# Reordering of the expert accumulation on the vector engine in the FFN phase, and separate DMA semaphores for weight chunks and decay rows in the attention phase

A Trainium2 kernel in raw Bass, reviewed for correctness before it was run.

## The reference

~~~python
import numpy as np
import jax
import jax.numpy as jnp
def _softmax(x, axis=-1):
    return jax.nn.softmax(x, axis=axis)
def _gelu(x):
    return jax.nn.gelu(x, approximate=True)
def _silu(x):
    return jax.nn.silu(x)
def _sigmoid(x):
    return jax.nn.sigmoid(x)
def _layernorm(x, axis=-1, eps=1e-05):
    m = jnp.mean(x, axis=axis, keepdims=True)
    v = jnp.var(x, axis=axis, keepdims=True)
    return (x - m) / jnp.sqrt(v + eps)
def _scatter_add(tgt, idx, src, axis=0):
    return tgt.at[idx].add(src)
def _segment_sum(src, seg, n):
    return jax.ops.segment_sum(src, seg, n)
kernel_name = 'mk_recurrent_d1_jaxref_r8_1e04d5'
def setup_inputs(seed: int=0):
    np.random.seed(seed)
    _w = jnp.asarray
    def _L0_attn_setup():
        import jax, jax.numpy as jnp
        import numpy as np
        HIDDEN = 256
        NKH, NVH, HD, K = (16, 32, 128, 4)
        KDIM = NKH * HD
        VDIM = NVH * HD
        CONV = 2 * KDIM + VDIM
        EXP = NVH // NKH
        def _l2norm(a):
            n = jnp.sqrt(jnp.sum(a * a, axis=-1, keepdims=True))
            return a / jnp.maximum(n, 1e-12)
        def _reference_tuple_inner(x, W_qkv, W_z, W_b, W_a, conv_w, dt_bias, A_log, norm_w, W_out):
            B, T, _ = x.shape
            qkv = jnp.einsum('bth,ch->btc', x, W_qkv)
            z = jnp.einsum('bth,vh->btv', x, W_z)
            b_raw = jnp.einsum('bth,nh->btn', x, W_b)
            a_raw = jnp.einsum('bth,nh->btn', x, W_a)
            qkv_t = jnp.swapaxes(qkv, 1, 2)
            padded = jnp.concatenate([jnp.zeros((B, CONV, K - 1), x.dtype), qkv_t], axis=2)
            w = conv_w[:, 0, :]
            conv = sum((w[None, :, j:j + 1] * padded[:, :, j:j + T] for j in range(K)))
            conv = jax.nn.silu(conv)
            new_conv_buf = padded[..., T:]
            qkvc = jnp.swapaxes(conv, 1, 2)
            q = qkvc[..., :KDIM].reshape(B, T, NKH, HD)
            kk = qkvc[..., KDIM:2 * KDIM].reshape(B, T, NKH, HD)
            v = qkvc[..., 2 * KDIM:].reshape(B, T, NVH, HD)
            q = jnp.repeat(q, EXP, axis=2)
            kk = jnp.repeat(kk, EXP, axis=2)
            q = _l2norm(q)
            kk = _l2norm(kk)
            beta = jax.nn.sigmoid(b_raw)
            g = -jnp.exp(A_log) * jax.nn.softplus(a_raw + dt_bias)
            decay = jnp.exp(g)
            state0 = jnp.zeros((B, NVH, HD, HD), x.dtype)
            tm = lambda a: jnp.moveaxis(a, 1, 0)
            def step(state, inp):
                q_t, k_t, v_t, b_t, d_t = inp
                state = state * d_t[..., None, None]
                Sk = jnp.einsum('bhi,bhij->bhj', k_t, state)
                delta = (v_t - Sk) * b_t[..., None]
                state = state + jnp.einsum('bhi,bhj->bhij', k_t, delta)
                o = jnp.einsum('bhi,bhij->bhj', q_t, state)
                return (state, o)
            state, o = jax.lax.scan(step, state0, (tm(q), tm(kk), tm(v), tm(beta), tm(decay)))
            o = jnp.moveaxis(o, 0, 1)
            zz = z.reshape(B, T, NVH, HD)
            y = o * jax.nn.silu(zz)
            y = y * jax.lax.rsqrt(jnp.mean(y * y, axis=-1, keepdims=True) + 1e-06) * norm_w
            out = jnp.einsum('btv,ov->bto', y.reshape(B, T, VDIM), W_out)
            return (out, state, new_conv_buf)
        key = jax.random.key(seed)
        ks = jax.random.split(key, 8)
        s = 0.02
        B, T = (2, 256)
        return {'x': jax.random.normal(ks[0], (B, T, HIDDEN), jnp.float32), 'W_qkv': jax.random.normal(ks[1], (CONV, HIDDEN), jnp.float32) * s, 'W_z': jax.random.normal(ks[2], (VDIM, HIDDEN), jnp.float32) * s, 'W_b': jax.random.normal(ks[3], (NVH, HIDDEN), jnp.float32) * s, 'W_a': jax.random.normal(ks[4], (NVH, HIDDEN), jnp.float32) * s, 'conv_w': jax.random.normal(ks[5], (CONV, 1, K), jnp.float32) * 0.1, 'dt_bias': jnp.ones((NVH,), jnp.float32), 'A_log': jnp.zeros((NVH,), jnp.float32), 'norm_w': jnp.ones((HD,), jnp.float32), 'W_out': jax.random.normal(ks[6], (HIDDEN, VDIM), jnp.float32) * s}
    _L0_attn_in = _L0_attn_setup()
    def _L0_ffn_setup():
        import jax, jax.numpy as jnp
        import numpy as np
        TOP_K = 2
        def _gelu(v):
            return jax.nn.gelu(v, approximate=False)
        key = jax.random.key(seed)
        ks = jax.random.split(key, 7)
        B, T, D, I, E = (2, 256, 256, 1024, 8)
        s = 0.02
        return {'x': jax.random.normal(ks[0], (B, T, D), jnp.float32), 'rw1': jax.random.normal(ks[1], (D, D // 2), jnp.float32) * s, 'rw2': jax.random.normal(ks[2], (D // 2, E), jnp.float32) * s, 'w1': jax.random.normal(ks[3], (E, D, I), jnp.float32) * s, 'b1': jax.random.normal(ks[4], (E, I), jnp.float32) * s, 'w2': jax.random.normal(ks[5], (E, I, D), jnp.float32) * s, 'b2': jax.random.normal(ks[6], (E, D), jnp.float32) * s}
    _L0_ffn_in = _L0_ffn_setup()
    _d = {'L0_attn_x': _L0_attn_in['x'], 'L0_attn_W_qkv': _L0_attn_in['W_qkv'], 'L0_attn_W_z': _L0_attn_in['W_z'], 'L0_attn_W_b': _L0_attn_in['W_b'], 'L0_attn_W_a': _L0_attn_in['W_a'], 'L0_attn_conv_w': _L0_attn_in['conv_w'], 'L0_attn_dt_bias': _L0_attn_in['dt_bias'], 'L0_attn_A_log': _L0_attn_in['A_log'], 'L0_attn_norm_w': _L0_attn_in['norm_w'], 'L0_attn_W_out': _L0_attn_in['W_out'], 'L0_ffn_rw1': _L0_ffn_in['rw1'], 'L0_ffn_rw2': _L0_ffn_in['rw2'], 'L0_ffn_w1': _L0_ffn_in['w1'], 'L0_ffn_b1': _L0_ffn_in['b1'], 'L0_ffn_w2': _L0_ffn_in['w2'], 'L0_ffn_b2': _L0_ffn_in['b2']}
    _x0 = _d['L0_attn_x']
    _d['L0_attn_x'] = jax.random.normal(jax.random.fold_in(jax.random.key(seed), 1), (8, 256, 256), dtype=_x0.dtype)
    del _x0
    return _d
def reference(L0_attn_x, L0_attn_W_qkv, L0_attn_W_z, L0_attn_W_b, L0_attn_W_a, L0_attn_conv_w, L0_attn_dt_bias, L0_attn_A_log, L0_attn_norm_w, L0_attn_W_out, L0_ffn_rw1, L0_ffn_rw2, L0_ffn_w1, L0_ffn_b1, L0_ffn_w2, L0_ffn_b2):
    def _L0_attn_ref(x, W_qkv, W_z, W_b, W_a, conv_w, dt_bias, A_log, norm_w, W_out):
        import jax, jax.numpy as jnp
        import numpy as np
        HIDDEN = 256
        NKH, NVH, HD, K = (16, 32, 128, 4)
        KDIM = NKH * HD
        VDIM = NVH * HD
        CONV = 2 * KDIM + VDIM
        EXP = NVH // NKH
        def _l2norm(a):
            n = jnp.sqrt(jnp.sum(a * a, axis=-1, keepdims=True))
            return a / jnp.maximum(n, 1e-12)
        def _reference_tuple_inner(x, W_qkv, W_z, W_b, W_a, conv_w, dt_bias, A_log, norm_w, W_out):
            B, T, _ = x.shape
            qkv = jnp.einsum('bth,ch->btc', x, W_qkv)
            z = jnp.einsum('bth,vh->btv', x, W_z)
            b_raw = jnp.einsum('bth,nh->btn', x, W_b)
            a_raw = jnp.einsum('bth,nh->btn', x, W_a)
            qkv_t = jnp.swapaxes(qkv, 1, 2)
            padded = jnp.concatenate([jnp.zeros((B, CONV, K - 1), x.dtype), qkv_t], axis=2)
            w = conv_w[:, 0, :]
            conv = sum((w[None, :, j:j + 1] * padded[:, :, j:j + T] for j in range(K)))
            conv = jax.nn.silu(conv)
            new_conv_buf = padded[..., T:]
            qkvc = jnp.swapaxes(conv, 1, 2)
            q = qkvc[..., :KDIM].reshape(B, T, NKH, HD)
            kk = qkvc[..., KDIM:2 * KDIM].reshape(B, T, NKH, HD)
            v = qkvc[..., 2 * KDIM:].reshape(B, T, NVH, HD)
            q = jnp.repeat(q, EXP, axis=2)
            kk = jnp.repeat(kk, EXP, axis=2)
            q = _l2norm(q)
            kk = _l2norm(kk)
            beta = jax.nn.sigmoid(b_raw)
            g = -jnp.exp(A_log) * jax.nn.softplus(a_raw + dt_bias)
            decay = jnp.exp(g)
            state0 = jnp.zeros((B, NVH, HD, HD), x.dtype)
            tm = lambda a: jnp.moveaxis(a, 1, 0)
            def step(state, inp):
                q_t, k_t, v_t, b_t, d_t = inp
                state = state * d_t[..., None, None]
                Sk = jnp.einsum('bhi,bhij->bhj', k_t, state)
                delta = (v_t - Sk) * b_t[..., None]
                state = state + jnp.einsum('bhi,bhj->bhij', k_t, delta)
                o = jnp.einsum('bhi,bhij->bhj', q_t, state)
                return (state, o)
            state, o = jax.lax.scan(step, state0, (tm(q), tm(kk), tm(v), tm(beta), tm(decay)))
            o = jnp.moveaxis(o, 0, 1)
            zz = z.reshape(B, T, NVH, HD)
            y = o * jax.nn.silu(zz)
            y = y * jax.lax.rsqrt(jnp.mean(y * y, axis=-1, keepdims=True) + 1e-06) * norm_w
            out = jnp.einsum('btv,ov->bto', y.reshape(B, T, VDIM), W_out)
            return (out, state, new_conv_buf)
        return _reference_tuple_inner(x, W_qkv, W_z, W_b, W_a, conv_w, dt_bias, A_log, norm_w, W_out)[0]
    def _L0_ffn_ref(x, rw1, rw2, w1, b1, w2, b2):
        import jax, jax.numpy as jnp
        import numpy as np
        TOP_K = 2
        def _gelu(v):
            return jax.nn.gelu(v, approximate=False)
        logits = _gelu(x @ rw1) @ rw2
        probs = jax.nn.softmax(logits, axis=-1)
        wgt, idx = jax.lax.top_k(probs, TOP_K)
        E = w1.shape[0]
        out = jnp.zeros_like(x)
        for e in range(E):
            Ye = _gelu(x @ w1[e] + b1[e]) @ w2[e] + b2[e]
            Ce = _gelu(b1[e]) @ w2[e] + b2[e]
            for k in range(TOP_K):
                mask = idx[..., k] == e
                active = jnp.any(mask).astype(x.dtype)
                term = jnp.where(mask[..., None], Ye, Ce)
                out = out + active * wgt[..., k:k + 1] * term
        return out
    x = L0_attn_x
    xn = _layernorm(x, axis=-1)
    s = _L0_attn_ref(xn, L0_attn_W_qkv, L0_attn_W_z, L0_attn_W_b, L0_attn_W_a, L0_attn_conv_w, L0_attn_dt_bias, L0_attn_A_log, L0_attn_norm_w, L0_attn_W_out)
    g = _silu(_L0_ffn_ref(xn, L0_ffn_rw1, L0_ffn_rw2, L0_ffn_w1, L0_ffn_b1, L0_ffn_w2, L0_ffn_b2))
    x = x + s * g
    return x
_drawn_inputs = setup_inputs
def setup_inputs(seed=0):
    import zlib
    import numpy as np
    out = dict(_drawn_inputs(seed))
    spreads = {'L0_attn_dt_bias': (1.0, 0.6), 'L0_attn_A_log': (0.0, 0.8), 'L0_attn_norm_w': (1.0, 0.6)}
    factors = {'L0_attn_W_qkv': 8.0,
     'L0_attn_W_z': 8.0,
     'L0_attn_W_b': 8.0,
     'L0_attn_W_a': 8.0,
     'L0_attn_conv_w': 8.0,
     'L0_attn_W_out': 8.0,
     'L0_ffn_rw1': 8.0,
     'L0_ffn_rw2': 8.0,
     'L0_ffn_w1': 8.0,
     'L0_ffn_b1': 8.0,
     'L0_ffn_w2': 8.0,
     'L0_ffn_b2': 8.0}
    for name, (base, spread) in spreads.items():
        noise = np.random.default_rng([zlib.crc32(name.encode()), seed]).standard_normal(out[name].shape)
        drawn = base * np.exp(spread * noise) if base else spread * noise
        out[name] = jnp.asarray(drawn.astype(out[name].dtype))
    for name, factor in factors.items():
        out[name] = (out[name] * factor).astype(out[name].dtype)
    return out
~~~

## The kernel before

This version deadlocked:

~~~text
DeadlockException: Deadlock detected!
simulate(): machine quiescent with 17 timeline(s) still parked — deadlock:
  core 0 I-1801: parked on DeviceAcquire { device: Engine { engine: PE, component: WAIT_STAGE }, role: OTHER, parts: DeviceParts { mask: 65535, mode: 0 } }
  core 0 I-1801: parked on SemWait { wait: SyncWait { sync_type: semaphore, id: 123, ant_name: Some("hidden_gelu"), wait_mode: sem_ge_reg, wait_value: None, wait_reg: Some("PE_tmp_1798") }, receive_overhead_ns: 29 }
  core 0 I-1802: parked on DeviceAcquire { device: Engine { engine: PE, component: WAIT_STAGE }, role: OTHER, parts: DeviceParts { mask: 65535, mode: 0 } }
  core 0 I-1803: parked on DeviceAcquire { device: Engine { engine: PE, component: WAIT_STAGE }, role: OTHER, parts: DeviceParts { mask: 65535, mode: 0 } }
  core 0 I-1804: parked on DeviceAcquire { device: Engine { engine: PE, component: WAIT_STAGE }, role: OTHER, parts: DeviceParts { mask: 65535, mode: 0 } }
  core 0 I-1805: parked on DeviceAcquire { device: Engine { engine: PE, component: WAIT_STAGE }, role: OTHER, parts: DeviceParts { mask: 65535, mode: 0 } }
  core 0 I-1806: parked on DeviceAcquire { device: Engine { engine: PE, component: WAIT_STAGE }, role: OTHER, parts: DeviceParts { mask: 65535, mode: 0 } }
  core 0 I-1808: parked on DeviceAcquire { device: Engine { engine: PE, component: WAIT_STAGE }, role: OTHER, parts: DeviceParts { mask: 65535, mode: 0 } }
[cut]
~~~

Parts that the change does not touch are left out, as marked.

~~~python
from contextlib import ExitStack
import numpy as np
import concourse.bass as bass
from concourse import mybir
F32 = mybir.dt.float32
F16 = mybir.dt.float16
ALU = mybir.AluOpType
ACT = mybir.ActivationFunctionType
AX_X = mybir.AxisListType.X
ds = bass.ds
P = 128
H = 256
KH = H // P
T = 256
NE = 8
I = 1024
IC = I // P
G = 512
NLEV = 7
FW = KH * 768
OW = 2 * H
FCH = FW // 8
OCH = OW // 8
LAG = 0
def setup_phase(nc, ctx, A, S, NB, NHK):
    NT = NB * 2
    N = NB * T
    NG = N // G
    NV = 2 * NHK
    W2 = 64
    with ExitStack() as c:
        def sb(name, shape, dt=F32):
            return c.enter_context(nc.sbuf_tensor(name, shape, dt))
        def sem(name):
            return c.enter_context(nc.semaphore(name))
# ... lines 36 to 89 left out
        pt = [c.enter_context(nc.psum_tensor(f"tr{i}", [P, 2, KH, P], F32)) for i in range(2)]
        pab = [c.enter_context(nc.psum_tensor(f"ab_ps{i}", [P, G], F32)) for i in range(2)]
        plg = c.enter_context(nc.psum_tensor("lg_ps", [P, NT, NE], F32))
        pgt = c.enter_context(nc.psum_tensor("gt_ps", [P, 2, 8, W2], F32))
        pct = c.enter_context(nc.psum_tensor("ct_ps", [P, 512], F32))
        xs, xh, xl, ident, ident4 = S["xs"], S["xh"], S["xl"], S["ident"], S["ident4"]
        NSMALL = 13
        block = c.enter_context(nc.Block())
        @block.sync
        def _(sp):
            for t in range(0, NT, 4):
                k = min(4, NT - t)
                sp.dma_start(xs[:, t:t + k, :], A["x"].rearrange("(n p) h -> p n h", p=P)[:, t:t + k, :]).then_inc(s_x, 16)
            for dst, src in ((wab, "wab"), (rw1, "rw1"), (rw2, "rw2"), (dtb, "dtb"), (alog, "alog"),
                             (ident, "ident"), (ident4, "ident4"), (S["inj"], "inj"), (S["nmask32"], "nmask"),
                             (S["cw"], "cw"), (S["nw"], "nw"), (S["b1"], "b1"), (rank, "rank")):
                sp.dma_start(dst[:], A[src]).then_inc(s_c, 16)
            sp.wait_ge(s_v, 16)
            sp.dma_start(A["dscr"], dcut[0:NV, :]).then_inc(s_st, 16)
            sp.wait_ge(s_st, 16)
        @block.gpsimd
        def _(pool):
# ... lines 112 to 145 left out
        def _(dve):
# ... lines 147 to 178 left out
            dve.wait_ge(s_abc, NG)
            step(v.tensor_scalar(zrow[:], ab[0:32, :], dtb[:, 0:1], None, ALU.add))
            dve.wait_ge(s_a, 6)
            step(v.tensor_scalar(erow[32:64, :], erow[32:64, :], 1.0, None, ALU.add))
            step(v.reciprocal(gb[32:64, :], erow[32:64, :]))
            step(v.tensor_scalar(nega[:], expa[:], -1.0, None, ALU.mult))
            step(v.scalar_tensor_tensor(drow[:], zrow[:], 0.0, drow[:], ALU.max, ALU.add))
            dve.wait_ge(s_a, 7)
            first = lambda a: a[:].rearrange("p (n t) -> p n t", t=P)[:, :, 0:1]
# ... lines 188 to 190 left out
            step(v.memset(first(dcut), 0.0))
            step(v.tensor_tensor_scan(gb[0:32, :], dcut[:], zrow[:], 0.0, ALU.mult, ALU.add))
            step(v.memset(cnt[:], 0.0))
            step(v.memset(S["accf"][:], 0.0))
# ... lines 195 to 206 left out
            dve.wait_ge(s_a, 8)
            step(v.tensor_reduce(red[:], t0[:], AX_X, ALU.add))
            step(v.reciprocal(red[:], red[:]))
            step(v.tensor_tensor(pr[:], t0[:], bc(red), ALU.mult))
            for m, w in ((m0, w0), (m1, w1)):
# ... lines 212 to 216 left out
                if m is m0:
                    step(v.scalar_tensor_tensor(pr[:], m[:], -4.0, pr[:], ALU.mult, ALU.add))
            step(v.tensor_reduce(cnt[:, 0:NE], m0[:].rearrange("p n e -> p e n"), AX_X, ALU.add))
            step(v.tensor_reduce(cnt[:, NE:2 * NE], m1[:].rearrange("p n e -> p e n"), AX_X, ALU.add))
            step(v.tensor_tensor(m0[:], m0[:], bc(w0), ALU.mult))
            step(v.tensor_tensor(m1[:], m1[:], bc(w1), ALU.mult))
            step(v.tensor_tensor(S["gate"][:], m0[:], m1[:], ALU.add))
            dve.wait_ge(s_cnt, 1)
            step(v.tensor_scalar(actv[:], pct[:, 0:2 * NE], 0.0, None, ALU.is_gt))
# ... lines 226 to 228 left out
            step(v.tensor_tensor(m1[:], act1, bc(w1), ALU.mult))
            step(v.tensor_tensor(S["gc"][:, :, 0:NE], m0[:], m1[:], ALU.add))
            v.tensor_tensor(S["gc"][:, :, NE:2 * NE], S["gc"][:, :, 0:NE], S["gate"][:], ALU.subtract).then_inc(s_ct, 1)
        @block.tensor
# ... lines 233 to 272 left out
def ffn_phase(nc, A, S, NB, NHK):
    NT, N = NB * 2, NB * T
    NG = N // G
    TG = G // P
    W1 = KH * I
    WX = W1 + IC * H
    NJ = NE * NG
    xh, xl, accf = S["xh"], S["xl"], S["accf"]
    gate = S["gate"][:].rearrange("p n e -> p (n e)")
    with ExitStack() as c:
        def sb(name, shape, dt=F32):
            return c.enter_context(nc.sbuf_tensor(name, shape, dt))
        def sem(name):
            return c.enter_context(nc.semaphore(name))
# ... lines 287 to 298 left out
        hid_ps = [c.enter_context(nc.psum_tensor(f"hid_ps{i}", [P, G], F32)) for i in range(2)]
        out_ps = c.enter_context(nc.psum_tensor("ffn_ps", [P, 2 * TG * H], F32))
        cg_ps = c.enter_context(nc.psum_tensor("cg_ps", [P, 512], F32))
        tail_ps = c.enter_context(nc.psum_tensor("tail_ps", [P, 512], F32))
# ... lines 303 to 320 left out
        s_sg = sem("gate_silu")
        block = c.enter_context(nc.Block())
        NTL = NT // 4
        @block.sync
        def _(sp):
            sp.dma_start(tail_r[0:NE, :], A["b2"]).then_inc(s_b2, 16)
            sp.dma_start(raw[:], A["wffn"][0]).then_inc(s_raw, 16)
            with sp.Fori(1, NE) as e:
                sp.wait_ge(s_split, e * 2)
                sp.dma_start(raw[:], A["wffn"][ds(e, 1)].rearrange("e p n -> (e p) n")).then_inc(s_raw, 16)
            with sp.Fori(0, NE) as e:
                sp.wait_ge(s_cgc, e + 2)
                sp.dma_start(A["cgscr"][ds(e, 1), :], cg[:, ds(e * H, H)]).then_inc(s_cgd, 16)
            sp.wait_ge(s_cgd, 16 * NE)
            sp.dma_start(tail_r[NE:2 * NE, :], A["cgscr"]).then_inc(s_b2, 16)
            sp.wait_ge(s_b2, 32)
        @block.gpsimd
        def _(pool):
# ... lines 339 to 363 left out
                        if k == 0:
                            act.wait_ge(s_out, e * NG + g + 1)
                        act.wait_ge(s_g32, n + 3)
                        nc.scalar.copy(gh[:, ds(g % 2 * (IC * G) + k * G, G)], g32[k % 2][:]).then_inc(s_gh, 1)
            for i in range(NT // 2):
                act.wait_ge(s_toa, i + 1)
                nc.scalar.activation(accf[:, 2 * i:2 * i + 2, :], accf[:, 2 * i:2 * i + 2, :], ACT.Silu).then_inc(s_sg, 1)
        @block.vector
        def _(dve):
            dve.sem_inc(s_gl, 2)
            dve.sem_inc(s_acc, 2)
            dve.sem_inc(s_cgc, 1)
            dve.wait_ge(s_gb, 2)
            nc.vector.tensor_tensor(gb1l[:], gb1[:], gb1h[:], ALU.subtract).then_inc(s_gbl, 1)
            def add(e, g):
                dve.wait_ge(s_out, e * NG + g + 3)
                dve.wait_ge(s_acc, e * NG + g + 2)
                for t in range(TG):
                    dst = accf[:].rearrange("p n h -> p (n h)")[:, ds(g * (TG * H) + t * H, H)]
                    last = nc.vector.scalar_tensor_tensor(
                        dst, out_ps[:, ds(g % 2 * (TG * H) + t * H, H)], gate[:, ds(e + g * (TG * NE) + t * NE, 1)],
                        dst, ALU.mult, ALU.add)
                last.then_inc(s_acc, 1)
            def low(e, g, k):
                dve.wait_ge(s_gh, e * (NG * IC) + g * IC + (k + 1))
                part = ds(g % 2 * (IC * G) + k * G, G)
                nc.vector.tensor_tensor(gl[:, part], g32[k % 2][:], gh[:, part], ALU.subtract).then_inc(s_gl, 1)
            with dve.Fori(0, NE) as e:
                for k in range(IC):
                    low(e, 0, k)
                with dve.Fori(1, NG) as g:
                    for k in range(IC):
                        low(e, g, k)
                        if k == 2:
                            add(e, g - 1)
                add(e, NG - 1)
                dve.wait_ge(s_cg, e + 1)
                nc.vector.tensor_copy(cg[:, ds(e * H, H)], cg_ps[0:1, 0:H]).then_inc(s_cgc, 1)
            for q in range(NTL):
                dve.wait_ge(s_tl, q + 1)
                nc.vector.tensor_copy(tail_l[:, q * 512:(q + 1) * 512], tail_ps[0:2 * NE, :]).then_inc(s_tlc, 1)
            dve.wait_ge(s_acc, NE * NG + 2)
            for i in range(NT // 2):
                dve.wait_ge(s_to, i + 1)
                nc.vector.tensor_tensor(accf[:, 2 * i:2 * i + 2, :].rearrange("p t h -> p (t h)"),
                                        accf[:, 2 * i:2 * i + 2, :].rearrange("p t h -> p (t h)"),
                                        hid_ps[i % 2][:], ALU.add).then_inc(s_toa, 1)
            dve.wait_ge(s_sg, NT // 2)
        @block.tensor
        def _(pe):
            pe.sem_inc(s_out, 2)
            def hidden(e, g, k):
                pe.wait_ge(s_g32, e * (NG * IC) + g * IC + (k + 1))
                for m, (w, x) in enumerate(((wh, xh), (wl, xh), (wh, xl))):
                    for kk in range(KH):
                        last = nc.tensor.matmul(hid_ps[k % 2][:], w[:, ds((e % 2) * WX + kk * I + k * P, P)],
                                                x[:, kk, ds(g * G, G)],
                                                start=(m == 0 and kk == 0), stop=(m == 2 and kk == KH - 1))
                last.then_inc(s_hid, 1)
            def product(e, g, k):
                pe.wait_ge(s_gl, e * (NG * IC) + g * IC + (k + 3))
                if k == 0:
                    pe.wait_ge(s_acc, e * NG + g + 1)
                for t in range(TG):
                    for m, (x, w) in enumerate(((gh, wh), (gh, wl), (gl, wh))):
                        last = nc.tensor.matmul(out_ps[:, ds(g % 2 * (TG * H) + t * H, H)],
                                                x[:, ds(g % 2 * (IC * G) + (k * G + t * P), P)],
                                                w[:, ds((e % 2) * WX + W1 + k * H, H)],
# ... lines 432 to 468 left out
def attention_phase(nc, A, S, NB, NHK):
    NT = NB * 2
    NJ = NB * NHK
# ... lines 472 to 474 left out
    with ExitStack() as c:
        def sb(name, shape, dt=F32):
            return c.enter_context(nc.sbuf_tensor(name, shape, dt))
# ... lines 478 to 480 left out
        def sem(name, owner):
            s = c.enter_context(nc.semaphore(name))
# ... lines 483 to 519 left out
        XX = ring("X_XT", [P, 4, 2, P], F16)
        nP = sb("neg_P", [P, 4, P], F16)
        XF = ring("XT_final", [P, 4, P], F16)
        Rh = sb("R_hi", [P, 2, P], F16)
        R1 = sb("R1", [P, 2, P])
        Dh = ring("D_hi", [P, 2, P], F16)
        rh = sb("residual", [P, 2, P], F16)
        Dl = ring("D_lo", [P, 2, P], F16)
        Sh = sb("S_hi", [P, 2, P], F16)
        Sl = sb("S_lo", [P, 2, P], F16)
        QS = sb("q_state", [P, 2, P])
        o1 = sb("o_chunk1", [P, 2, P])
        y = sb("y", [P, 2, 2, P])
        ysq = sb("y_sq", [P, 4, P])
        yss = sb("y_ss", [P, 4])
        yr = sb("y_rms", [P, 4])
        yn = sb("y_unit", [P, 4, P])
        yh = sb("y_hi", [P, 4, P], F16)
        yl = sb("y_lo", [P, 4, P], F16)
        yT = sb("yT", [P, 2, 4, P], F16)
        def bank(name, shape, dt=F32):
            return c.enter_context(nc.psum_tensor(name, shape, dt))
        b_qk = bank("b_qk", [P, 512])
        b_v = bank("b_v", [P, 512])
        b_z = bank("b_z", [P, 512])
        b_P = bank("b_P", [P, 512])
        b_X = bank("b_X", [P, 4, 2, P])
        b_s = bank("b_s", [P, 512])
        b_o = bank("b_o", [P, 512])
        b_qk4 = b_qk[:].rearrange("p (u t) -> p u t", u=4)
        b_v4 = b_v[:].rearrange("p (u t) -> p u t", u=4)
        b_qk16 = b_qk[:].bitcast(F16).rearrange("p (n t) -> p n t", t=P)
        b_s16 = b_s[:].bitcast(F16).rearrange("p (n t) -> p n t", t=P)
        b_s4 = b_s[:].rearrange("p (u t) -> p u t", u=4)
        b_o4 = b_o[:].rearrange("p (c v t) -> p c v t", c=2, v=2)
        b_P4 = b_P[:].rearrange("p (u t) -> p u t", u=4)
        s_wld = c.enter_context(nc.semaphore("weight_chunk_loaded"))
        s_dbc = c.enter_context(nc.semaphore("decay_rows_loaded"))
        s_done = c.enter_context(nc.semaphore("output_stored"))
        s_pz = c.enter_context(nc.semaphore("padding_zeroed"))
        s_ssum = c.enter_context(nc.semaphore("ssq_summed"))
        s_ysum = c.enter_context(nc.semaphore("y_ss_summed"))
        s_mul = c.enter_context(nc.semaphore("branches_multiplied"))
        s_wf = sem("front_weights_split", "pool")
        s_wo = sem("out_weights_split", "pool")
        s_wt = sem("weight_step", "pool")
        s_rn = sem("rnorm_ready", "pool")
        s_E1 = sem("E_incl_ready", "pool")
        s_Eb = sem("E_strict_beta_ready", "pool")
        s_E1b = sem("E_incl_beta_ready", "pool")
        s_kws = sem("k_weighted_step", "pool")
        s_kw = sem("k_weighted_ready", "pool")
        s_Al = sem("A_lo_ready", "pool")
        s_Ml = sem("M_lo_ready", "pool")
        s_yr = sem("y_rms_ready", "pool")
        s_rqk = sem("qk_raw_in_psum", "pe")
        s_rv = sem("v_raw_in_psum", "pe")
        s_z = sem("z_in_psum", "pe")
        s_tqk = sem("qk_tok_in_psum", "pe")
        s_tv = sem("v_tok_in_psum", "pe")
        s_T = sem("qkT_in_psum", "pe")
        s_kk = sem("kk_qk_in_psum", "pe")
        s_P = sem("inv_P_in_psum", "pe")
        s_Z = sem("inv_X_in_psum", "pe")
        s_d0 = sem("first_solve_in_psum", "pe")
        s_rs = sem("residual_in_psum", "pe")
        s_dd = sem("correction_in_psum", "pe")
        s_o = sem("o_in_psum", "pe")
        s_S = sem("state_in_psum", "pe")
        s_KQ = sem("k_q_state_in_psum", "pe")
        s_yT = sem("yT_in_psum", "pe")
# ... lines 591 to 611 left out
        s_cv = sem("conv_v_ready", "dve")
        s_ssq = sem("ssq_ready", "dve")
        s_qkn = sem("qk_unit_ready", "dve")
        s_qkl = sem("qk_lo_ready", "dve")
        s_qkT = sem("qkT_ready", "dve")
        s_g = sem("gates_ready", "dve")
        s_Es = sem("E_strict_ready", "dve")
        s_A = sem("A_ready", "dve")
        s_M = sem("M_ready", "dve")
        s_nP = sem("neg_P_ready", "dve")
        s_r = sem("residual_ready", "dve")
        s_Sl = sem("S_lo_ready", "dve")
        s_R1 = sem("R1_ready", "dve")
        s_o1 = sem("o_chunk1_ready", "dve")
        s_y = sem("y_ready", "dve")
        s_yss = sem("y_ss_ready", "dve")
        s_yn = sem("y_unit_ready", "dve")
        s_yl = sem("y_lo_ready", "dve")
        s_yTc = sem("yT_ready", "dve")
        s_acc = sem("out_added", "dve")
        s_fin = sem("final_step", "dve")
        def ready(eng, s, n):
            eng.wait_ge(s, n + (1 + C0))
        def spare(eng, s, n, slots=1):
            eng.wait_ge(s, n + (1 + C0 - slots))
        def start(eng, owner):
            for s in owners[owner]:
                eng.sem_inc(s, C0)
        block = c.enter_context(nc.Block())
        @block.sync
        def _(sp):
            CH = FCH + OCH
            sp.dma_start(wraw[:].rearrange("p (b n) -> p b n", b=8),
                         A["wattn"][0:8].rearrange("b p n -> p b n")).then_inc(s_wld, 16)
            with sp.Fori(0, NJ // 2) as i:
                for u in range(2):
                    j, hk, b = 2 * i + u, i // 4, i % 4 * 2 + u
                    spare(sp, s_Es, j, 2)
                    sp.dma_start(dbc[u][:], A["dscr"][ds(hk * 2, 2), ds(b * T, T)]
                                 .partition_broadcast(P)).then_inc(s_dbc, 16)
                    spare(sp, s_wf, j + 8, 8)
                    spare(sp, s_wo, j + 8, 8)
                    sp.dma_start(wraw[:, ds(b * CH, CH)],
                                 A["wattn"][ds(j + 8, 1)].rearrange("b p n -> (b p) n")).then_inc(s_wld, 16)
            sp.wait_ge(s_wld, 16 * (NJ + 1))
            for t in range(0, NT, 4):
                sp.wait_ge(s_fin, C0 + t // 4 + 1)
                sp.dma_start(A["out"].rearrange("(n p) h -> p n h", p=P)[:, t:t + 4, :], xs[:, t:t + 4, :]).then_inc(s_done, 16)
            sp.wait_ge(s_done, 16 * (NT // 4))
        @block.gpsimd
        def _(pool):
            start(pool, "pool")
            CH = FCH + OCH
            g = nc.gpsimd
            def split_front(q, head, part):
                src = wraw[:, ds(part * CH, FCH)]
                dst = ds(head % 2 * FW + part * FCH, FCH)
                g.tensor_copy(wfh[:, dst], src).then_inc(s_wt, 1)
                ready(pool, s_wt, q * 3)
                g.tensor_tensor(wfl[:, dst], src, wfh[:, dst], ALU.subtract).then_inc(s_wf, 1)
            def split_out(q, head, part):
                dst = ds(head % 2 * OW + part * OCH, OCH)
                g.tensor_tensor(wscl[:], wraw[:, ds(part * CH + FCH, OCH)], S["nw"][:, 0:1].to_broadcast([P, OCH]),
                                ALU.mult).then_inc(s_wt, 1)
                ready(pool, s_wt, q * 3 + 1)
                g.tensor_copy(woh[:, dst], wscl[:]).then_inc(s_wt, 1)
                ready(pool, s_wt, q * 3 + 2)
                g.tensor_tensor(wol[:, dst], wscl[:], woh[:, dst], ALU.subtract).then_inc(s_wo, 1)
            pool.wait_ge(s_wld, 16)
            for q in range(8):
                split_front(q, 0, q)
                if q:
                    ready(pool, s_wo, q - 1)
                split_out(q, 0, q)
            def decays(j, p):
                ready(pool, s_Es, j)
                ready(pool, s_g, j)
                spare(pool, s_M, j)
                spare(pool, s_kws, j * 2, 2)
                g.tensor_tensor(E1[:], Es[:], S["ident4"][:].rearrange("p (u t) -> p u t", u=4), ALU.add).then_inc(s_E1, 1)
                b = beta[:].rearrange("p v c -> p (v c)").unsqueeze(2).to_broadcast([P, 4, P])
                spare(pool, s_A, j)
                g.tensor_tensor(Eb[:], Es[:], b, ALU.mult).then_inc(s_Eb, 1)
                ready(pool, s_E1, j)
                g.tensor_tensor(E1b[:], E1[:], b, ALU.mult).then_inc(s_E1b, 1)
            def unit(j):
                ready(pool, s_ssq, j)
                spare(pool, s_qkn, j)
                g.tensor_tensor(rn[:], ssq[:], S["half"][:], ALU.pow).then_inc(s_rn, 1)
            def weigh_k(j, p):
                ready(pool, s_qkn, j)
                ready(pool, s_E1b, j)
                spare(pool, s_kw, j)
                wend = E1b[:].rearrange("p (v c) t -> p v c t", v=2)[:, :, 0, P - 1:P].to_broadcast([P, 2, P])
                g.tensor_tensor(kw[:], qkn[:, 0:1, :].to_broadcast([P, 2, P]), wend, ALU.mult).then_inc(s_kws, 1)
                ready(pool, s_kws, j * 2)
                spare(pool, s_S, j, 2)
                g.tensor_copy(kwh[p][:], kw[:]).then_inc(s_kws, 1)
                ready(pool, s_kws, j * 2 + 1)
                g.tensor_tensor(kwl[p][:], kw[:], kwh[p][:], ALU.subtract).then_inc(s_kw, 1)
            def low_parts(j, p):
                ready(pool, s_Ah, j)
                g.tensor_tensor(Al[p][:], A32[:], Ah[p][:], ALU.subtract).then_inc(s_Al, 1)
                ready(pool, s_Mh, j)
                g.tensor_tensor(Ml[p][:], M32[:], Mh[p][:], ALU.subtract).then_inc(s_Ml, 1)
            def rms(j):
                ready(pool, s_yss, j)
                spare(pool, s_yn, j)
                g.tensor_tensor(yr[:], yss[:], S["half"][:], ALU.pow).then_inc(s_yr, 1)
            with pool.Fori(0, NJ // 2) as i:
                for u in range(2):
                    j, hk, b = 2 * i + u, i // 4, i % 4 * 2 + u
                    decays(j, u)
                    unit(j)
                    weigh_k(j, u)
                    low_parts(j, u)
                    rms(j)
                    pool.wait_ge(s_wld, j * 16 + 32)
                    spare(pool, s_z, hk * 8 + 7, 8)
                    split_front(j + 8, hk + 1, b)
                    spare(pool, s_out, hk * 8 + 7, 8)
                    ready(pool, s_wo, j + 7)
                    split_out(j + 8, hk + 1, b)
        @block.scalar
        def _(act):
            start(act, "act")
            a = nc.scalar
            def pads(j):
                ready(act, s_rqk, j)
                spare(act, s_cqk, j)
                a.copy(pad[:, 0:2, 3:T + 3], b_qk[:].rearrange("p (m t) -> p m t", m=2)).then_inc(s_pqk, 1)
                ready(act, s_rv, j)
                spare(act, s_cv, j)
                a.copy(pad[:, 2:4, 3:T + 3], b_v[:].rearrange("p (m t) -> p m t", m=2)).then_inc(s_pv, 1)
            def silus(j, p):
                ready(act, s_z, j)
                spare(act, s_y, j * 2 + 1, 4)
                a.activation(sz[p][:], b_z[:].rearrange("p (c v t) -> p c v t", c=2, v=2), ACT.Silu).then_inc(s_sz, 1)
                ready(act, s_cqk, j)
                spare(act, s_tqk, j)
                a.activation(act4[:, 0:2, :], cv[:, 0:2, :], ACT.Silu).then_inc(s_sqk, 1)
                ready(act, s_cv, j)
                spare(act, s_tv, j)
                a.activation(act4[:, 2:4, :], cv[:, 2:4, :], ACT.Silu).then_inc(s_sv, 1)
            def squares(j, p):
                ready(act, s_tqk, j)
                spare(act, s_ssq, j)
                a.activation(sq[:], b_qk4, ACT.Square).then_inc(s_sq, 1)
                ready(act, s_tv, j)
                spare(act, s_R1, j, 2)
                spare(act, s_r, j * 2, 4)
# ... lines 763 to 814 left out
            def y_hi(j):
# ... lines 816 to 818 left out
                a.copy(yh[:], yn[:]).then_inc(s_yh, 1)
            with act.Fori(0, NJ // 2) as i:
                for u in range(2):
                    j, hk, b = 2 * i + u, i // 4, i % 4 * 2 + u
                    pads(j)
                    silus(j, u)
# ... lines 825 to 837 left out
        def _(dve):
# ... lines 839 to 841 left out
            dve.wait_ge(s_pz, 1)
            def conv(j, hk, half, src, out):
                ready(dve, src, j)
                spare(dve, (s_sqk, s_sv)[half], j)
                for tap in range(3, -1, -1):
                    for m in range(2 * half, 2 * half + 2):
                        n = (3 - tap) * 2 + m % 2 + 7 * half
                        w = S["cw"][:, ds(hk * 16 + (m * 4 + tap), 1)]
                        if tap == 3:
                            ins = v.tensor_scalar(cv[:, m, :], pad[:, m, 3:T + 3], w, None, ALU.mult)
                        else:
                            ready(dve, s_tap, j * 14 + (n - 2))
                            ins = v.scalar_tensor_tensor(cv[:, m, :], pad[:, m, tap:tap + T], w, cv[:, m, :],
                                                         ALU.mult, ALU.add)
                        ins.then_inc(s_tap if (tap, m % 2) != (0, 1) else out, 1)
            def norms(j):
                ready(dve, s_sq, j)
                spare(dve, s_rn, j)
                v.tensor_reduce(ssq[:], sq[:], AX_X, ALU.add).then_inc(s_ssum, 1)
                dve.wait_ge(s_ssum, j + 1)
                v.tensor_scalar(ssq[:], ssq[:], 1e-24, None, ALU.max).then_inc(s_ssq, 1)
            def unit(j):
                ready(dve, s_rn, j)
                spare(dve, s_qkh, j)
                spare(dve, s_kws, j * 2, 2)
                v.tensor_tensor(qkn[:], b_qk4, rn[:].unsqueeze(2).to_broadcast([P, 4, P]), ALU.mult).then_inc(s_qkn, 1)
                ready(dve, s_qkh, j)
                spare(dve, s_T, j)
                v.tensor_tensor(qkl[:], qkn[:], qkh[:], ALU.subtract).then_inc(s_qkl, 1)
            def qk_T(j, p):
                ready(dve, s_T, j)
                spare(dve, s_KQ, j, 2)
                v.tensor_copy(qkT[p][:].rearrange("p a c x t -> p (a c x) t"), b_qk16).then_inc(s_qkT, 1)
            def gates(j, hk, b, p):
                spare(dve, s_Eb, j)
                spare(dve, s_E1b, j)
                spare(dve, s_QS, j, 2)
                spare(dve, s_R1, j, 2)
                col = S["col"][:].rearrange("p n w -> p (n w)")
                hk2, tile = hk * 2, b * 2
                for ch in range(2):
                    v.tensor_copy(beta[:, :, ch], col[:, ds((tile + ch) * 64 + (hk2 + 32), 2)])
                v.tensor_copy(gin[p][:], col[:, ds((tile + 1) * 64 + hk2, 2)])
                v.tensor_copy(ngin[p][:], S["ngin"][:].rearrange("p n w -> p (n w)")[:, ds((tile + 1) * 32 + hk2, 2)]).then_inc(s_g, 1)
                dve.wait_ge(s_dbc, j * 16 + 16)
                spare(dve, s_E1, j)
                v.tensor_tensor_scan(Es[:].rearrange("p u t -> p (u t)"), S["inj"][:],
                                     dbc[p][:].rearrange("p v t -> p (v t)"), 0.0, ALU.add, ALU.mult).then_inc(s_Es, 1)
            def matrices(j):
                kk = b_v[:].rearrange("p (c x t) -> p c x t", c=2, x=2)
                four = lambda m: m[:].rearrange("p (v c) t -> p v c t", v=2)
                ready(dve, s_kk, j)
                ready(dve, s_Eb, j)
                spare(dve, s_Al, j)
                for w in range(2):
                    ins = v.tensor_tensor(four(A32)[:, w], kk[:, :, 0, :], four(Eb)[:, w], ALU.mult)
                ins.then_inc(s_A, 1)
                ready(dve, s_E1b, j)
                spare(dve, s_Ml, j)
                for w in range(2):
                    ins = v.tensor_tensor(four(M32)[:, w], kk[:, :, 1, :], four(E1b)[:, w], ALU.mult)
                ins.then_inc(s_M, 1)
            def mask(j, k):
                n = j * NLEV + k
                ready(dve, s_P, n)
                spare(dve, s_Z, n)
                v.tensor_tensor(nP[:], b_P4, S["nmask"][:, k, :].unsqueeze(1).to_broadcast([P, 4, P]),
                                ALU.mult).then_inc(s_nP, 1)
            def residual(j, p, ch):
                n = j * 2 + ch
                ready(dve, s_rs, n)
                spare(dve, s_dd, n)
                v.tensor_tensor(rh[:], vtok[p][:, :, 0, :] if ch == 0 else R1[:], b_s4[:, 0:2, :],
                                ALU.subtract).then_inc(s_r, 1)
            def state(j, p):
                ready(dve, s_Sh, j)
                spare(dve, s_KQ, j)
                v.tensor_tensor(Sl[:], b_s4[:, 0:2, :], Sh[:], ALU.subtract).then_inc(s_Sl, 1)
# ... lines 920 to 922 left out
                for w in range(2):
                    ins = v.scalar_tensor_tensor(R1[:, w, :], b_s4[:, w, :], ngin[p][:, w:w + 1], vtok[p][:, w, 1, :],
                                                 ALU.mult, ALU.add)
                ins.then_inc(s_R1, 1)
            def gated(j, p, ch):
# ... lines 928 to 932 left out
                if ch:
                    ready(dve, s_QS, j)
                    v.tensor_tensor(o1[:], o, QS[:], ALU.add).then_inc(s_o1, 1)
                    ready(dve, s_o1, j)
                    o = o1[:]
                v.tensor_tensor(y[:, ch], o, sz[p][:, ch], ALU.mult).then_inc(s_y, 1)
            def rms(j):
                ready(dve, s_ysq, j)
                spare(dve, s_yr, j)
                v.tensor_reduce(yss[:], ysq[:], AX_X, ALU.add).then_inc(s_ysum, 1)
                dve.wait_ge(s_ysum, j + 1)
                v.tensor_scalar(yss[:], yss[:], 1.0 / P, 1e-6, ALU.mult, ALU.add).then_inc(s_yss, 1)
                ready(dve, s_yr, j)
                spare(dve, s_yh, j)
                v.tensor_tensor(yn[:], y[:].rearrange("p c v t -> p (c v) t"),
                                yr[:].unsqueeze(2).to_broadcast([P, 4, P]), ALU.mult).then_inc(s_yn, 1)
                ready(dve, s_yh, j)
                spare(dve, s_yT, j)
                v.tensor_tensor(yl[:], yn[:], yh[:], ALU.subtract).then_inc(s_yl, 1)
            def y_T(j):
                ready(dve, s_yT, j)
                spare(dve, s_out, j)
                v.tensor_copy(yT[:].rearrange("p a u t -> p (a u) t"), b_s16).then_inc(s_yTc, 1)
            def add(j, b):
                ready(dve, s_out, j)
                spare(dve, s_acc, j)
                dst = acca[:].rearrange("p n h -> p (n h)")[:, ds(b * 2 * H, 2 * H)]
                v.tensor_tensor(dst, dst, b_o[:], ALU.add).then_inc(s_acc, 1)
            with dve.Fori(0, NJ // 2) as i:
                for u in range(2):
                    j, hk, b = 2 * i + u, i // 4, i % 4 * 2 + u
                    conv(j, hk, 0, s_pqk, s_cqk)
                    conv(j, hk, 1, s_pv, s_cv)
                    gates(j, hk, b, u)
                    norms(j)
                    unit(j)
                    qk_T(j, u)
                    matrices(j)
                    for k in range(NLEV):
                        mask(j, k)
                    residual(j, u, 0)
                    gated(j, u, 0)
                    state(j, u)
                    residual(j, u, 1)
                    gated(j, u, 1)
                    rms(j)
                    y_T(j)
                    add(j, b)
            ready(dve, s_acc, NJ - 1)
            for t in range(0, NT, 4):
                v.tensor_tensor(acca[:, t:t + 4, :], acca[:, t:t + 4, :], accf[:, t:t + 4, :], ALU.mult).then_inc(s_mul, 1)
                dve.wait_ge(s_mul, t // 4 + 1)
                v.tensor_tensor(xs[:, t:t + 4, :], xs[:, t:t + 4, :], acca[:, t:t + 4, :], ALU.add).then_inc(s_fin, 1)
        @block.tensor
        def _(pe):
            start(pe, "pe")
            mm = nc.tensor.matmul
            def project(j, hk, b):
                pe.wait_ge(s_wf, hk * 8 + (8 + C0))
                base, tok = hk % 2 * FW, b * T
                def block_of(out, m):
                    for n, (w, x) in enumerate(((wfh, xh), (wfl, xh), (wfh, xl))):
                        for k in range(KH):
                            last = mm(out, w[:, ds(base + k * 768 + m * P, P)], x[:, k, ds(tok, T)],
                                      start=(n == 0 and k == 0), stop=(n == 2 and k == KH - 1))
                    return last
                spare(pe, s_qkT, j)
# ... lines 1000 to 1039 left out
            def level(j, p, k):
# ... lines 1041 to 1046 left out
                X = XX[k % 2]
# ... lines 1048 to 1110 left out
            def y_T(j):
# ... lines 1112 to 1115 left out
                last.then_inc(s_yT, 1)
            def out(j, hk):
                ready(pe, s_yTc, j)
                pe.wait_ge(s_wo, hk * 8 + (8 + C0))
                base = hk % 2 * OW
                for ch in range(2):
                    for w in range(2):
# ... lines 1123 to 1125 left out
                last.then_inc(s_out, 1)
            with pe.Fori(0, NJ // 2) as i:
                for u in range(2):
                    j, hk, b = 2 * i + u, i // 4, i % 4 * 2 + u
                    project(j, hk, b)
                    to_tokens(j)
                    to_channels(j)
# ... lines 1133 to 1140 left out
                    y_T(j)
                    out(j, hk)
def build(nc, A, NB, NHK):
    NT, N = NB * 2, NB * T
    with ExitStack() as c:
        def sb(name, shape, dt=F32):
            return c.enter_context(nc.sbuf_tensor(name, shape, dt))
        S = {
# ... lines 1149 to 1172 left out
def shape_constants():
    t = np.arange(P)
    ident = np.eye(P, dtype=np.float32)
    ident4 = np.tile(ident, (1, 4))
    starts = np.tile(np.eye(P, k=1, dtype=np.float32), (1, 4))
# ... lines 1178 to 1181 left out
    rank = np.tile(np.arange(NE, 0, -1, dtype=np.float32), (P, 1))
    return {"ident": ident, "ident4": ident4, "inj": starts, "nmask": masks, "rank": rank}
def kernel(L0_attn_x, L0_attn_W_qkv, L0_attn_W_z, L0_attn_W_b, L0_attn_W_a, L0_attn_conv_w, L0_attn_dt_bias,
# ... lines 1185 to 1191 left out
    NB = x.shape[0]
    wqkv, wz, wout = g(L0_attn_W_qkv), g(L0_attn_W_z), g(L0_attn_W_out)
    NHK = wz.shape[0] // 256
    K = NHK * P
# ... lines 1196 to 1200 left out
    chunks = chunks.transpose(0, 2, 1, 3).reshape(NHK * 8, P, FCH + OCH)
    wattn = np.concatenate([chunks, np.zeros((8, P, FCH + OCH), np.float32)], axis=0)
    cw = g(L0_attn_conv_w)[:, 0, :]
    cw = np.stack([cw[:K].reshape(NHK, P, 4), cw[K:2 * K].reshape(NHK, P, 4),
# ... lines 1205 to 1217 left out
    arrays = {
        "x": x.reshape(NB * T, H),
        "wattn": wattn,
        "wffn": np.concatenate([w1, w2], axis=2),
        "cw": cw,
# ... lines 1223 to 1234 left out
    A = {n[3:]: nc.dram_tensor(n, a.shape, mybir.dt.from_np(a.dtype), kind="ExternalInput").ap() for n, a in arrays.items()}
    A["dscr"] = nc.dram_tensor("decay_scratch", (2 * NHK, NB * T), F32, kind="Internal").ap()
    A["cgscr"] = nc.dram_tensor("bias_only_scratch", (NE, H), F32, kind="Internal").ap()
    A["out"] = nc.dram_tensor("out", (NB * T, H), F32, kind="ExternalOutput").ap()
# ... lines 1239 to 1242 left out
~~~

## The change

In the FFN phase, the vector engine now produces all eight low-order parts of a token group before it adds the previous group's expert output. This lets the tensor engine, which interleaves the hidden and output products, keep moving. In the attention phase, the streamed weight chunks and decay rows each get one semaphore per parity, and the initial eight-chunk load gets its own. A chunk load is issued only after the previous load of the same parity has been waited for and split, so each count belongs to one transfer.

~~~diff
--- before.py
+++ after.py
@@ -393,10 +393,9 @@
                     low(e, 0, k)
                 with dve.Fori(1, NG) as g:
                     for k in range(IC):
                         low(e, g, k)
-                        if k == 2:
-                            add(e, g - 1)
+                    add(e, g - 1)
                 add(e, NG - 1)
                 dve.wait_ge(s_cg, e + 1)
                 nc.vector.tensor_copy(cg[:, ds(e * H, H)], cg_ps[0:1, 0:H]).then_inc(s_cgc, 1)
             for q in range(NTL):
@@ -552,10 +551,11 @@
         b_s16 = b_s[:].bitcast(F16).rearrange("p (n t) -> p n t", t=P)
         b_s4 = b_s[:].rearrange("p (u t) -> p u t", u=4)
         b_o4 = b_o[:].rearrange("p (c v t) -> p c v t", c=2, v=2)
         b_P4 = b_P[:].rearrange("p (u t) -> p u t", u=4)
-        s_wld = c.enter_context(nc.semaphore("weight_chunk_loaded"))
-        s_dbc = c.enter_context(nc.semaphore("decay_rows_loaded"))
+        s_wld0 = c.enter_context(nc.semaphore("first_weights_loaded"))
+        s_wld = [c.enter_context(nc.semaphore(f"weight_chunk_loaded{i}")) for i in range(2)]
+        s_dbc = [c.enter_context(nc.semaphore(f"decay_rows_loaded{i}")) for i in range(2)]
         s_done = c.enter_context(nc.semaphore("output_stored"))
         s_pz = c.enter_context(nc.semaphore("padding_zeroed"))
         s_ssum = c.enter_context(nc.semaphore("ssq_summed"))
         s_ysum = c.enter_context(nc.semaphore("y_ss_summed"))
@@ -641,20 +641,19 @@
         @block.sync
         def _(sp):
             CH = FCH + OCH
             sp.dma_start(wraw[:].rearrange("p (b n) -> p b n", b=8),
-                         A["wattn"][0:8].rearrange("b p n -> p b n")).then_inc(s_wld, 16)
+                         A["wattn"][0:8].rearrange("b p n -> p b n")).then_inc(s_wld0, 16)
             with sp.Fori(0, NJ // 2) as i:
                 for u in range(2):
                     j, hk, b = 2 * i + u, i // 4, i % 4 * 2 + u
                     spare(sp, s_Es, j, 2)
                     sp.dma_start(dbc[u][:], A["dscr"][ds(hk * 2, 2), ds(b * T, T)]
-                                 .partition_broadcast(P)).then_inc(s_dbc, 16)
-                    spare(sp, s_wf, j + 8, 8)
+                                 .partition_broadcast(P)).then_inc(s_dbc[u], 16)
+                    spare(sp, s_wf, j + 8, 2)
                     spare(sp, s_wo, j + 8, 8)
                     sp.dma_start(wraw[:, ds(b * CH, CH)],
-                                 A["wattn"][ds(j + 8, 1)].rearrange("b p n -> (b p) n")).then_inc(s_wld, 16)
-            sp.wait_ge(s_wld, 16 * (NJ + 1))
+                                 A["wattn"][ds(j + 8, 1)].rearrange("b p n -> (b p) n")).then_inc(s_wld[u], 16)
             for t in range(0, NT, 4):
                 sp.wait_ge(s_fin, C0 + t // 4 + 1)
                 sp.dma_start(A["out"].rearrange("(n p) h -> p n h", p=P)[:, t:t + 4, :], xs[:, t:t + 4, :]).then_inc(s_done, 16)
             sp.wait_ge(s_done, 16 * (NT // 4))
@@ -676,9 +675,9 @@
                 ready(pool, s_wt, q * 3 + 1)
                 g.tensor_copy(woh[:, dst], wscl[:]).then_inc(s_wt, 1)
                 ready(pool, s_wt, q * 3 + 2)
                 g.tensor_tensor(wol[:, dst], wscl[:], woh[:, dst], ALU.subtract).then_inc(s_wo, 1)
-            pool.wait_ge(s_wld, 16)
+            pool.wait_ge(s_wld0, 16)
             for q in range(8):
                 split_front(q, 0, q)
                 if q:
                     ready(pool, s_wo, q - 1)
@@ -725,9 +724,9 @@
                     unit(j)
                     weigh_k(j, u)
                     low_parts(j, u)
                     rms(j)
-                    pool.wait_ge(s_wld, j * 16 + 32)
+                    pool.wait_ge(s_wld[u], i * 16 + 16)
                     spare(pool, s_z, hk * 8 + 7, 8)
                     split_front(j + 8, hk + 1, b)
                     spare(pool, s_out, hk * 8 + 7, 8)
                     ready(pool, s_wo, j + 7)
@@ -871,9 +870,9 @@
             def qk_T(j, p):
                 ready(dve, s_T, j)
                 spare(dve, s_KQ, j, 2)
                 v.tensor_copy(qkT[p][:].rearrange("p a c x t -> p (a c x) t"), b_qk16).then_inc(s_qkT, 1)
-            def gates(j, hk, b, p):
+            def gates(i, j, hk, b, p):
                 spare(dve, s_Eb, j)
                 spare(dve, s_E1b, j)
                 spare(dve, s_QS, j, 2)
                 spare(dve, s_R1, j, 2)
@@ -882,9 +881,9 @@
                 for ch in range(2):
                     v.tensor_copy(beta[:, :, ch], col[:, ds((tile + ch) * 64 + (hk2 + 32), 2)])
                 v.tensor_copy(gin[p][:], col[:, ds((tile + 1) * 64 + hk2, 2)])
                 v.tensor_copy(ngin[p][:], S["ngin"][:].rearrange("p n w -> p (n w)")[:, ds((tile + 1) * 32 + hk2, 2)]).then_inc(s_g, 1)
-                dve.wait_ge(s_dbc, j * 16 + 16)
+                dve.wait_ge(s_dbc[p], i * 16 + 16)
                 spare(dve, s_E1, j)
                 v.tensor_tensor_scan(Es[:].rearrange("p u t -> p (u t)"), S["inj"][:],
                                      dbc[p][:].rearrange("p v t -> p (v t)"), 0.0, ALU.add, ALU.mult).then_inc(s_Es, 1)
             def matrices(j):
@@ -962,9 +961,9 @@
                 for u in range(2):
                     j, hk, b = 2 * i + u, i // 4, i % 4 * 2 + u
                     conv(j, hk, 0, s_pqk, s_cqk)
                     conv(j, hk, 1, s_pv, s_cv)
-                    gates(j, hk, b, u)
+                    gates(i, j, hk, b, u)
                     norms(j)
                     unit(j)
                     qk_T(j, u)
                     matrices(j)
~~~

## The check

The check is the build for the chip, then a run in the instruction-level simulator with its race detector on. The run must end, and the outputs must be finite and agree with the reference within bounds. The ways it can end:

A. it passes
B. a data race: two accesses to the same memory (SBUF, PSUM or DRAM) that nothing orders, a PSUM bank conflict among them
C. a semaphore race: a wait that different increments can meet, or an increment or clear that is not ordered with a wait and can change what the wait sees
D. deadlock or hang: instructions wait on each other for ever, whether the build finds the cycle, the simulator stops, or the run times out
E. NaN or inf turns up in an output or on the way
F. wrong values: finite, but they differ from the reference by more than the check allows
G. a read of memory that was never written or still holds another tile's data, or an access out of bounds
H. the build refuses the kernel: no space, an operand or instruction that the hardware rules do not allow, or a check of the builder such as low-precision accumulation
I. the chip stops the program with an error

## The review, before the run

**FFN progress.** NG = 4, IC = 8.
- `s_g32` appears to be preset to 2. `hidden(e, g, k)` then needs the gelu two steps back, and that gelu needs `low` two further steps back.
- The group-sized halves of `gh` and `gl` suggest that PE issues `product(e, g-1, k)` after `hidden(e, g, k)`.
- Old order: DVE stopped after `low(e, g, 2)`. Gelu could reach k=4 and hidden k=6, and `hidden(e, g, 7)` waited for gelu k=5. `product(e, g-1, 7)` was behind it, which matches PE parked on `hidden_gelu`.
- New order: all eight `low` calls precede `add(e, g - 1)`, so hidden k=7 and product k=7 can both issue. No `low` depends on `add(e, g-1)`.
- `product(e, g-1, 0)` needs the add two groups earlier (`s_acc`, e*NG+g+1, preset 2). DVE finished that add in an earlier trip. Expert boundaries give the same distances.

**FFN buffers.**
- `add` waits `s_out` at n+3 (preset 2 plus product n) and `s_acc` at n+2, so earlier read-modify-writes of `accf` are finished.
- `out_ps` spans four banks, two per group parity. The later add reads the parity PE is not writing, and PE returns to it only after that add.
- `gh` waits for product n-2 at k=0, and `gl` inherits that through `s_gh`. Safe.
- Two 256-column sums share each `out_ps` bank. The Trainium skill's PSUM page says a start flag clears the written bits of the whole bank, so the flags in the cut lines must start only once per bank. They are unchanged but not visible.

**Weight chunks.**
- The Trainium skill's DMA page warns that two transfers in flight on one semaphore can satisfy a wait meant for the first. The parity split must therefore leave one transfer per semaphore.
- `spare(sp, s_wf, j + 8, 2)` is s_wf >= C0+j+7, so split_front 0..j+6 are done. Split j+6 runs in Pool trip j-2, after that trip's `pool.wait_ge(s_wld[u], i * 16 + 16)`. Load j therefore starts after load j-2 was observed.
- Load 2i+u is number i+1 on its semaphore, so the target 16(i+1) is exact.
- Slot reuse: `spare(sp, s_wo, j + 8, 8)` means split_out(j) is done, and split_front(j) is covered by j+6. Safe.
- Startup: j=0 and j=1 need fronts 0..6 and 0..7, both from the prologue. j=2 needs front 8, from Pool trip 0. No cycle.
- The dropped final SP wait is covered, since Pool waits for every one of the NJ loads.

**Decay rows.**
- Row load j waits for scan j-2, which itself followed `dve.wait_ge(s_dbc[p], i * 16 + 16)`. That orders both the buffer and the count.
- SP issues row j after passing the chunk wait of j-1, which needs only Pool trip j-3. No cycle with DVE.
- `gates` receives `i`, and its only visible call passes it.

**Other counts.** `s_tap` has 14 increments per trip and waits at n-2, which fits. `s_wt` has three per chunk and fits. `s_b2`, `s_cgd` and `s_done` are waited for only at full totals. `residual` for chunk 1 reads `R1` without its own wait. It should be ordered through `s_rs`, if PE's residual derives from the ACT copy of `R1`.

**Build and numerics.** The old text built, and this adds three semaphores and no memory. The arithmetic is the same apart from when an add runs. The router and the f16 triangular inverse carry ordinary precision risk.

**Least trust.** The attention body deserves the least trust. The reported run stopped in the FFN, so this run may be the first to exercise it under the race detector. Bank `b_s` serves residuals, state, k/q-state products and the y transposes, with both DVE and ACT as likely readers. The waits before the `R1` update are among the cut lines. A missing wait there would be a bank conflict. Nothing visible shows one.

Chances: A 0.47, B 0.17, C 0.05, D 0.11, E 0.03, F 0.11, G 0.03, H 0.02, I 0.01.

Forecast: A

## The result

The version passed the check.

## Why

The earlier run points to the FFN part. PE was parked on a semaphore wait for `hidden_gelu`. Its declaration is left out, but the visible PE wait that fits the name is `s_g32` in `hidden`.

**The cycle.** PE's issue order is also left out, so that part is inferred.
- In code order DVE ran `low(e, g, 2)`, then `add(e, g - 1)`, then `low(e, g, 3)`.
- PE seems to issue `hidden(e, g, 7)` before `product(e, g-1, 7)`.
- The add waits `dve.wait_ge(s_out, e * NG + g + 3)`, which for group g-1 needs its last product.
- That product stood behind `hidden(e, g, 7)`, which needs gelu k=5.
- Gelu 5 reuses a `g32` slot and so appears to need `low(e, g, 3)`, which stood behind the add.

The old placement fell one `low` short. By this count, an add after `k == 3` would also break the cycle (not run). The new version finishes all eight `low` calls first, so no `low` of group g waits behind the add.

**The later add stays safe.** The halves of `out_ps` are chosen by `g % 2`. PE re-enters a half only after `pe.wait_ge(s_acc, e * NG + g + 1)`. With the preset of 2, that means every add up to two groups back is done. One count less would no longer cover that half's last add; the order would then rest on `s_gl` and DVE's program order, in which `add(e, g - 2)` precedes `low(e, g, 0)`. `dve.wait_ge(s_acc, e * NG + g + 2)` orders the read-modify-writes of `accf`.

**Expert edge.** `add(e, NG - 1)` precedes every `low(e + 1, 0, k)`. This works only if PE can issue `product(e, NG-1, 7)` without first needing a `low` of the next expert. The shape of DVE's loop suggests PE drains its pipeline per expert. The pass agrees, though the lines are left out.

**Weight chunks.** `spare(sp, s_wf, j + 8, 2)` asks for s_wf >= C0 + j + 7, so `split_front` of chunk j+6 is done. Pool runs that split in trip j-2, after `pool.wait_ge(s_wld[u], i * 16 + 16)`. Load j thus starts only after load j-2, the previous one on its semaphore, was observed. With 8 slots left in that line, SP could pass it while load j-2 was still in flight. Two loads would then feed one count (not run). `spare(sp, s_wo, j + 8, 8)` covers reuse of the chunk's slot in `wraw`. The eight zero chunks appended to `wattn` keep index `j + 8` in bounds.

**Decay rows.** Row load j waits for scan j-2 through `spare(sp, s_Es, j, 2)`, and that scan followed `dve.wait_ge(s_dbc[p], i * 16 + 16)`. This orders both `dbc[u]` and the semaphore's count. Waiting on `j` instead of `i` there would ask at j=1 for 32 when that parity can have received only 16, since row load 3 waits for scan 1, and would hang (not run).

**The dropped SP wait.** Pool's last trips wait for 16 * NJ/2 on each parity, so no load outlives the phase unobserved.

**Not settled.** The two changes ran together. No run shows whether the shared semaphores alone would have failed the check. The margin on the output bounds, and the waits on `b_s` and `R1` in the left-out lines, are known only through the pass.

## On a chip

The Trainium skill's ScalarE page says activation functions are piecewise cubics fitted to per-function error budgets, and nothing shown says whether the simulator reproduces those errors, so the margin on a chip for Gelu, Silu and the other activations is open. The timing of the streamed loads against the splits is also untested on a chip, though by the visible waits the result does not depend on it.

## The review in hindsight

The forecast was right. Two steps decided it. One was the count showing that the old add left `hidden(e, g, 7)` one gelu short. The other was turning `spare(sp, s_wf, j + 8, 2)` into "split_front 0..j+6 are done", which leaves one load in flight per parity.

One real gap lies behind the sentence "Expert boundaries give the same distances." For the `s_acc` count that it follows, this holds, because the index runs on across experts. For the order of `low` and `add` it does not, and the review did not check that order. At the boundary `add(e, NG - 1)` comes before `low(e + 1, 0, 0)`, so DVE has done no `low` of the next expert when it waits. If PE interleaved `product(e, NG-1, k)` with `hidden(e+1, 0, k)`, hidden k=4 would need gelu 2, which needs `low(e+1, 0, 0)`, and the old kind of cycle would return. The visible DVE loop, with `low(e, 0, k)` alone and then `Fori(1, NG)`, points to a PE pipeline that drains per expert. That was the argument to make, marked as resting on left-out lines.

The chance of 0.17 on a data race rested mainly on left-out waits around `b_s`. It was fair caution, not a finding.

## What to carry to other kernels

When a consumer's step sits in the middle of a software-pipelined loop, count how far every other engine can run while that step waits; being short by a single slot can be enough for a deadlock. Do the same count separately at the loop's edges, where the order of steps differs. When DMAs in flight share a semaphore, a wait for less than their full total can be met by a mix of their partial increments, so where a wait takes such a count, check that the issue condition of each load comes after the wait on the previous load of the same semaphore.
